# A change to a kernel

A Trainium2 kernel in raw Bass. Each change is traced through the code before it is run; then its result is given, and at the end why.

## The inputs

The reference program's inputs, by name, type and shape:

~~~text
x: float32 [1250, 512]
src: int32 [20000]
dst: int32 [20000]
edge_weight: float32 [20000]
node_vec1: float32 [1250, 1]
L0_gnn_W: float32 [512, 512]
L1_gnn_f_w1: float32 [64, 16]
L1_gnn_f_b1: float32 [16]
L1_gnn_f_w2: float32 [16, 16]
L1_gnn_f_b2: float32 [16]
L1_gnn_s1_w: float32 [4, 16, 512]
L1_gnn_s1_b: float32 [4, 512]
L1_gnn_b1_w: float32 [4, 16, 512]
L1_gnn_b1_b: float32 [4, 512]
L1_gnn_wq: float32 [4, 512, 512]
L1_gnn_bq: float32 [4, 512]
L1_gnn_wk: float32 [4, 512, 512]
L1_gnn_bk: float32 [4, 512]
L1_gnn_wv: float32 [4, 512, 512]
L1_gnn_bv: float32 [4, 512]
L1_gnn_wo: float32 [4, 512, 512]
L1_gnn_bo: float32 [4, 512]
L1_gnn_s2_w: float32 [4, 16, 512]
L1_gnn_s2_b: float32 [4, 512]
L1_gnn_b2_w: float32 [4, 16, 512]
L1_gnn_b2_b: float32 [4, 512]
L1_gnn_m_w1: float32 [4, 512, 512]
L1_gnn_m_b1: float32 [4, 512]
L1_gnn_m_w2: float32 [4, 512, 512]
L1_gnn_m_b2: float32 [4, 512]
L2_gnn_eps: float32 [1]
L2_gnn_W1: float32 [512, 512]
L2_gnn_b1: float32 [512]
L2_gnn_gamma1: float32 [512]
L2_gnn_beta1: float32 [512]
L2_gnn_W2: float32 [512, 512]
L2_gnn_b2: float32 [512]
L2_gnn_gamma2: float32 [512]
L2_gnn_beta2: float32 [512]
L3_gnn_Ws: float32 [8, 512, 64]
L3_gnn_Wb: float32 [8, 64]
L3_gnn_a_w: float32 [8, 128]
L3_gnn_a_b: float32 [8]
~~~

## The kernel

This version passes the check below. Parts that the changes do not touch are left out, as marked.

~~~python
from contextlib import ExitStack
import numpy as np
import concourse.bass as bass
from concourse import mybir
ALU = mybir.AluOpType
ACT = mybir.ActivationFunctionType
AX = mybir.AxisListType
F32 = mybir.dt.float32
F32R = mybir.dt.float32r
BF16 = mybir.dt.bfloat16
F16 = mybir.dt.float16
I32 = mybir.dt.int32
NODES, DIM, EDGES = 1250, 512, 20000
# ... lines 14 to 24 stand in the diff
MASKED = -1.0e30
EPS = 1e-5
LAYERS1, HEADS1, HDIM1 = 4, 4, 128
COND, FREQS = 16, 32
# ... lines 29 to 31 left out
def packer(nc, start):
    at = [start]
    def place(name, shape, dtype):
        size = int(np.prod(shape[1:])) * (2 if dtype in (BF16, F16) else 4)
        t = nc.alloc_sbuf_tensor_at(name, shape, dtype, offset=SBUF_BASE + at[0])
        at[0] += -(-size // 32) * 32
        return t
    return place
def edge_bands(nc, fx, psum, src, dst, weight, count_rows, x):
    with ExitStack() as ctx:
        def sem(name):
            return ctx.enter_context(nc.semaphore(name))
        place = packer(nc, WORK1)
        rows_i = place("edge_rows_int", [128, 2, 2, TILE], I32)
# ... lines 46 to 68 stand in the diff
        count_src, weight_src, ident, ones = fx.count_src, fx.weight_src, fx.ident, fx.ones
        loaded = sem("edges_loaded")
        x_loaded = sem("x_loaded")
        consts = sem("constants_ready")
        floats = sem("edge_floats_ready")
        turned = sem("edges_turned")
        spread = sem("extremes_spread")
        colsok = sem("edge_columns_ready")
# ... lines 77 to 97 stand in the diff
            for a, v in enumerate((src, dst)):
                r = v.rearrange("(t e) -> t e", e=TILE)
                sp.dma_start(rows_i[:, a, 0, :], r[0:128, :]).then_inc(loaded, 16)
                sp.dma_start(rows_i[0:32, a, 1, :], r[128:ETILES, :]).then_inc(loaded, 16)
            r = weight.rearrange("(t e) -> t e", e=TILE)
# ... lines 103 to 118 stand in the diff
            pool.wait_ge(consts, 1)
            pool.affine_select(out=ident[:, :], in_=ident[:, :], compare_op=ALU.not_equal, fill=1.0,
                               base=0, pattern=[[-1, 128]], channel_multiplier=1).then_inc(consts, 1)
# ... lines 122 to 139 stand in the diff
            def step(ins):
                steps[0] += 1
                ins.then_inc(own, 1)
                dve.wait_ge(own, steps[0])
# ... lines 144 to 153 left out
            dve.wait_ge(consts, 6)
            for c, n in ((0, 128), (1, 32)):
                for e in range(2):
                    v.tensor_scalar(ext_b[0:n, e, c, :], ones[0:n, 0:BANDS], ext[0:n, e, c:c + 1], None,
                                    ALU.mult).then_inc(spread, 1)
            v.tensor_copy(ids[:, :], ids_i[:, :])
# ... lines 160 to 175 stand in the diff
            h = hit[0:BANDS]
            step(v.tensor_scalar(h[:, 0, :], high, band_at[0:BANDS, 0:1], None, ALU.is_ge))
            step(v.scalar_tensor_tensor(h[:, 1, :], low, band_at[0:BANDS, 1:2], h[:, 0, :], ALU.is_le, ALU.mult))
            step(v.tensor_tensor(h[:, 0, :], h[:, 1, :], up[0:BANDS, 1, :], ALU.mult))
# ... lines 180 to 187 stand in the diff
            for k in range(2):
                step(v.tensor_copy(row[0:1, k, :], psum[0:1, 5 * BANK + 64 * k:5 * BANK + 64 * k + BANDS]))
            step(v.tensor_tensor(row[0:1, 2, :], row[0:1, 1, :], row[0:1, 0, :], ALU.subtract))
            step(v.memset(row[0:1, 3, :], 1.0))
# ... lines 192 to 227 stand in the diff
            pe.wait_ge(floats, 6)
            for a in range(3):
                pe.transpose(psum[0:TILE, a * BANK:a * BANK + 128], rows_f[:, a, 0, :], ident[:, :]).then_inc(turned, 1)
                pe.transpose(psum[0:TILE, a * BANK + 128:a * BANK + ETILES], rows_f[0:32, a, 1, :],
                             ident[0:32, 0:32]).then_inc(turned, 1)
            pe.wait_ge(spread, 4)
            for e in range(2):
                for c, n in ((0, 128), (1, 32)):
                    pe.matmul(psum[0:BANDS, (3 + e) * BANK + 128 * c:(3 + e) * BANK + 128 * c + n], ext_b[0:n, e, c, :],
                              ident[0:n, 0:n], start=True, stop=True).then_inc(spread, 1)
            pe.wait_ge(spanned, 1)
            for k in range(2):
                mm = pe.matmul(psum[0:1, 5 * BANK + 64 * k:5 * BANK + 64 * k + BANDS], span[0:BANDS, k:k + 1],
                               ident[0:BANDS, 0:BANDS], start=True, stop=True)
# ... lines 242 to 311 stand in the diff
SLOT_A_AT = TURNED_AT + 2 * PLANE
SLOT_B_AT = SLOT_A_AT + PLANE
VALUES_AT = SLOT_B_AT + 4 * 5024
WORK_AT = VALUES_AT + TILES * DIM * 4
WORK_SIZE = 33280
HEADW_AT = WORK_AT + WORK_SIZE
CONDS_AT = HEADW_AT + 8192
FIXED_AT = CONDS_AT + 5024 + 4096 + 4096 + 4096
LAST_AT = WORK_AT + TILES * DIM * 4 + 640
ROW_TAIL = 2 * CHUNKS * DIM * 4
PI = float(np.pi)
class LastWeights:
    def __init__(self, nc):
        place = packer(nc, WORK_AT + TILES * DIM * 4)
# ... lines 326 to 330 left out
        place = packer(nc, LAST_AT)
        self.w_sb = place("projection_weights", [128, CHUNKS, DIM], F32)
        self.row_b = place("projection_bias_row", [128, DIM], F32)
class Fixed:
# ... lines 335 to 340 stand in the diff
        self.tiny = place("log_floor", [128, 1], F32)
        self.stats = place("norm_stats", [128, 2, 6], F32)
        self.moments = place("norm_moments", [128, 2, 2], F32)
# ... lines 344 to 349 left out
        self.nodes = packer(nc, WORK_AT)("nodes", [128, TILES, DIM], F32)
        self.count_src = packer(nc, LOGS_AT)("counts", [128, TILES, WIDE], F32)
        self.count_dst = packer(nc, LOGS_AT)("counts_by_target", [128, TILES, WIDE], F32)
        self.before = packer(nc, HEADW_AT)("layer_input", [128, TILES, DIM], F32)
        self.weight_src = packer(nc, TURNED_AT)("weights", [128, TILES, WIDE], F32)
        self.cond = packer(nc, CONDS_AT)("condition_parts", [96, NODES], F32R)
def wait_apart(eng, fx, sem, value):
    eng.wait_ge(sem, value)
    eng.sem_inc(fx.passed, 1)
def norm_stats(dve, fx, at, rows, own, own_value, var_ready):
    dve.bn_stats(fx.stats[0:TILE, at, :], rows).then_inc(own, 1)
    wait_apart(dve, fx, own, own_value)
    dve.bn_aggr(fx.moments[0:TILE, at, :], fx.stats[0:TILE, at, :]).then_inc(var_ready, 1)
def norm_std(nc, fx, at, std_ready):
    nc.scalar.activation(fx.std[0:TILE, at:at + 1], fx.moments[0:TILE, at, 1:2], ACT.Sqrt,
                         bias=fx.eps[0:TILE, :]).then_inc(std_ready, 1)
def norm_rows(dve, fx, at, out, rows, own, own_value):
    dve.reciprocal(fx.rstd[0:TILE, at:at + 1], fx.std[0:TILE, at:at + 1]).then_inc(own, 1)
    dve.wait_ge(own, own_value)
    return dve.tensor_scalar(out, rows, fx.moments[0:TILE, at, 0:1], fx.rstd[0:TILE, at:at + 1],
                             ALU.subtract, ALU.mult)
def log_counts(dve, counts, logs, scale, ready, own, steps):
    steps[0] += 1
    dve.tensor_scalar(counts, counts, 0.0, MASKED, ALU.is_equal, ALU.mult).then_inc(own, 1)
    dve.wait_ge(own, steps[0])
    dve.scalar_tensor_tensor(counts, logs, scale, counts, ALU.mult, ALU.add).then_inc(ready, 1)
def first_layer(nc, fx, psum, w0, noise, f_w1, f_b1, f_w2, f_b2, bq, bk, b1):
    with ExitStack() as ctx:
        def sem(name):
            return ctx.enter_context(nc.semaphore(name))
        place = packer(nc, TURNED_AT + TILES * WIDE * 4)
        sum_t = place("edge_sums_turned", [128, CHUNKS, NODES], F32)
        w_sb = place("first_weight", [128, CHUNKS, DIM], F32)
        place = packer(nc, VALUES_AT)
# ... lines 384 to 386 left out
        plain = place("condition_plain", [96, NODES], F32)
        logs = packer(nc, WORK_AT + TILES * DIM * 4)("plain_logs", [128, 2, NODES], F32)
        place = packer(nc, HEADW_AT)
# ... lines 390 to 417 left out
        def _(sp):
            sp.wait_ge(zeroed, 2)
            sp.dma_start(phase[:, :], noise.rearrange("n a -> a n").broadcast_to([2 * FREQS, NODES])).then_inc(n_loaded, 16)
# ... lines 421 to 431 left out
        def _(pool):
# ... lines 433 to 436 left out
            pool.iota(lane_i[:, :], [[0, 1]], base=0, channel_multiplier=1).then_inc(zeroed, 1)
        @block.vector
        def _(dve):
            steps = [0]
            def step(ins):
                steps[0] += 1
                ins.then_inc(own, 1)
                dve.wait_ge(own, steps[0])
# ... lines 445 to 469 left out
            for i in range(TILES + 1):
                if i < TILES:
                    row = fx.nodes[0:TILE, i, :]
                    dve.wait_ge(prod, i + 1)
                    dve.scalar_tensor_tensor(row, psum[0:TILE, (6 + i % 2) * BANK:(7 + i % 2) * BANK], 0.0, row,
                                             ALU.max, ALU.add).then_inc(added, 1)
                    dve.wait_ge(added, i + 1)
                    norm_stats(dve, fx, i % 2, row, stat_own, i + 1, var_ready)
                if i >= 1:
                    row = fx.nodes[0:TILE, i - 1, :]
# ... lines 480 to 482 left out
        def _(act):
# ... lines 484 to 489 left out
            nc.scalar.activation(plain[:, :], psum[0:96, 3 * BANK:3 * BANK + NODES], ACT.Identity, bias=fb2[:, :]).then_inc(cond_ready, 1)
# ... lines 491 to 540 left out
def second_layer(nc, fx, psum, spill, count_rows, wq, wk, wv, wo, m1, m2, bv, bo, b2, s1, sb1, t1, tb1, s2, sb2, t2, tb2):
    with ExitStack() as ctx:
        def sem(name):
            return ctx.enter_context(nc.semaphore(name))
        place = packer(nc, TURNED_AT)
        y_h = place("turned_high", [128, CHUNKS, NODES], F32R)
        y_l = place("turned_low", [128, CHUNKS, NODES], F32R)
        place = packer(nc, SLOT_A_AT)
# ... lines 549 to 551 left out
        place = packer(nc, SLOT_B_AT)
        wb = [place(f"slot_b_{p}", [128, CHUNKS, DIM], F32R) for p in ("high", "low")]
        row_b = place("slot_b_bias_row", [128, DIM], F32)
        place = packer(nc, SLOT_B_AT)
        qk = [[place(f"{w}_{p}", [128, NODES], F32R) for p in ("high", "low")] for w in ("queries", "keys")]
        place = packer(nc, VALUES_AT)
# ... lines 558 to 560 left out
        place = packer(nc, WORK_AT + TILES * DIM * 4)
# ... lines 562 to 564 left out
        place = packer(nc, WORK_AT)
# ... lines 566 to 571 left out
        place = packer(nc, CONDS_AT + 5024)
# ... lines 573 to 576 left out
        def sem(name):
            return ctx.enter_context(nc.semaphore("L1_" + name))
# ... lines 579 to 640 left out
        def cols(t):
# ... lines 642 to 646 left out
        def row_scores(dve, scores, i, T, scale):
            p = fx.peak[0:TILE, i % 2]
            dve.tensor_tensor_reduce(prob[0:TILE, i % 2, :], scores, fx.count_src[0:TILE, i, 0:NODES], scale, MASKED,
                                     ALU.add, ALU.max, p[:, 0:1]).then_inc(scored, 1)
            dve.wait_ge(scored, T + 1)
            dve.tensor_scalar(p[:, 1:2], p[:, 0:1], MASKED * 1e-5, -1.0, ALU.max, ALU.mult).then_inc(peaked, 1)
# ... lines 653 to 660 left out
        def _(sp):
# ... lines 662 to 665 left out
            def rows_of(w, b, c):
                return w[bass.ds(b, 1), c * 128:(c + 1) * 128, :].rearrange("a p n -> (a p) n")
            def head_of(w, b, h):
                return w[bass.ds(b, 1), :, h * HDIM1:(h + 1) * HDIM1].rearrange("a (c p) n -> p (a c) n", p=128)
            def condition(b, mats, ph):
                if ph == 1:
                    sp.wait_ge(conds_ready, 2 * b + 1)
                for k, (w, bias) in enumerate(mats):
                    sp.dma_start(raw[0:COND, k, :], w[bass.ds(b, 1)].rearrange("a c n -> (a c) n")).then_inc(raw_loaded, 16)
                    sp.dma_start(raw[COND:COND + 1, k, :], bias[bass.ds(b, 1), :]).then_inc(raw_loaded, 16)
# ... lines 676 to 681 stand in the diff
                    weight(b, i, rows_of(wv, b, i))
                bias_row(row_b, bv, b)
                for i in (0, 1):
                    weight(b, 4 + i, head_of((wq, wk)[i], b, 0))
                sp.wait_ge(y_ready, 20 * b + 10)
                sp.dma_start(spill[bass.ds(b, 1)].rearrange("a (t p) d -> p (a t) d", p=TILE), fx.nodes[0:TILE]).then_inc(x_spilled, 16)
# ... lines 688 to 699 left out
                for k, t in enumerate((0, TILES // 2)):
                    sp.dma_start(fx.nodes[0:TILE, t:t + TILES // 2],
                                 spill[bass.ds(b, 1), t * TILE:(t + TILES // 2) * TILE].rearrange("a (t p) d -> p (a t) d", p=TILE)).then_inc(x_back[k], 16)
# ... lines 703 to 712 left out
            sp.dma_start(fx.count_dst[0:TILE, :, 0:NODES],
                         count_rows[0:NODES, :].rearrange("(t p) s -> p t s", p=TILE)).then_inc(counts_loaded, 16)
# ... lines 715 to 719 left out
        def _(pool):
            def split(b, i, high, low):
# ... lines 722 to 727 left out
                nc.gpsimd.tensor_tensor(low, st, high.bitcast(F32), ALU.subtract).then_inc(w_ready, 1)
            def condition(b, ph):
                if ph == 1:
                    wait_apart(pool, fx, raw_loaded, 64 * (2 * b + ph + 1))
                    nc.gpsimd.tensor_copy(sw[64:96], raw[:, :, :]).then_inc(cond_own, 1)
                    wait_apart(pool, fx, cond_own, 4 * b + 2 * ph + 1)
                    nc.gpsimd.tensor_copy(sw[0:32], raw[:, :, :]).then_inc(cond_own, 1)
# ... lines 735 to 740 stand in the diff
            with pool.Fori(0, LAYERS1) as b:
                condition(b, 0)
                for i in range(4):
                    split(b, i, wa[0][:, i, :], wa[1][:, i, :])
                for i in (0, 1):
                    split(b, 4 + i, hw[:, 0, i], hw[:, 1, i])
                pool.wait_ge(bias_loaded, 48 * b + 16)
                for i in range(TILES + 1):
                    if i < TILES:
                        pool.wait_ge(v_copied, 10 * b + i + 1)
                        nc.gpsimd.tensor_tensor(vf[0:TILE, i % 2, :], vf[0:TILE, i % 2, :], row_b[0:TILE, :],
                                                ALU.add).then_inc(v_sum, 1)
                    if i >= 1:
                        t = i - 1
                        pool.wait_ge(v_high, 10 * b + t + 1)
                        nc.gpsimd.tensor_tensor(v_l[0:TILE, t, :], vf[0:TILE, t % 2, :], v_h[0:TILE, t, :],
                                                ALU.subtract).then_inc(v_low, 1)
                for h in range(HEADS1):
                    for j in range(TILES):
# ... lines 760 to 763 left out
                        nc.gpsimd.tensor_scalar(mass_diag[0:TILE, j % 2, :], fx.ident[0:TILE, 0:TILE],
                                                fx.mass[0:TILE, j, 2:3], None, ALU.mult).then_inc(diagonal, 1)
# ... lines 766 to 773 left out
                for i in range(12, 16):
                    pool.wait_ge(split_high, 24 * b + i + 1)
                    nc.gpsimd.tensor_tensor(wb[1][:, i - 12, :], stage[:, i % 2, :], wb[0][:, i - 12, :].bitcast(F32),
                                            ALU.subtract).then_inc(w_ready, 1)
                pool.wait_ge(bias_loaded, 48 * b + 32)
                for t in range(TILES):
                    if t % (TILES // 2) == 0:
                        pool.wait_ge(x_back[2 * t // TILES], 16 * b + 16)
                    nc.gpsimd.tensor_tensor(fx.nodes[0:TILE, t, :], fx.nodes[0:TILE, t, :], row_b[0:TILE, :],
                                            ALU.add).then_inc(x_biased, 1)
# ... lines 784 to 790 left out
                for t in range(TILES):
                    pool.wait_ge(y_ready, 20 * b + 10 + t + 1)
                    nc.gpsimd.tensor_tensor(fx.nodes[0:TILE, t, :], fx.nodes[0:TILE, t, :], row_a[0:TILE, :],
                                            ALU.add).then_inc(x2_biased, 1)
# ... lines 795 to 797 left out
        def _(pe):
# ... lines 799 to 813 left out
            def rows_product(t, n, weights, split=None, attended=None):
                for c in range(CHUNKS):
                    if split is not None:
                        pe.wait_ge(w_ready, split + c + 1)
# ... lines 818 to 827 left out
            with pe.Fori(0, LAYERS1) as b:
# ... lines 829 to 874 left out
                def turn(h, j):
                    pe.wait_ge(exped, 40 * b + 10 * h + j + 1)
                    for u in range(3):
                        U = 3 * j + u
                        if h > 0 or U >= 3:
                            pe.wait_ge(pt_low, 120 * b + 30 * h + U - 2)
# ... lines 881 to 884 left out
                def mass_on_rows(h, j):
# ... lines 886 to 888 left out
                    pe.matmul(bank(6)[:, cols(j % 2)], fx.ones[0:TILE, :], mass_diag[0:TILE, j % 2, :], start=True,
                              stop=True, skip_group_check=True).then_inc(rows_prod, 1)
# ... lines 891 to 952 left out
        def _(act):
# ... lines 954 to 965 left out
            with act.Fori(0, LAYERS1) as b:
# ... lines 967 to 1002 left out
                for h in range(HEADS1):
                    more = h < HEADS1 - 1
                    for i in range(TILES + 2):
# ... lines 1006 to 1008 left out
                        if 1 <= i <= TILES:
                            j = i - 1
                            for u in range(3):
                                U = 3 * j + u
# ... lines 1013 to 1052 left out
        def _(dve):
# ... lines 1054 to 1080 left out
            with dve.Fori(0, LAYERS1) as b:
# ... lines 1082 to 1109 left out
                for h in range(HEADS1):
                    more = h < HEADS1 - 1
                    for i in range(TILES + 2):
# ... lines 1113 to 1124 left out
                        if 1 <= i <= TILES:
                            j = i - 1
                            for u in range(3):
                                U = 3 * j + u
# ... lines 1129 to 1155 left out
                for n in range(GROUPS):
                    dve.wait_ge(h_rows, 20 * b + 4 * n + 4)
                    at = slice(250 * n, 250 * n + 250)
# ... lines 1159 to 1167 left out
def third_layer(nc, fx, lw, psum, eps, w1, b1, g1, be1, w2, b2, g2, be2, ws, wb, a_w, a_b):
    with ExitStack() as ctx:
        def sem(name):
            return ctx.enter_context(nc.semaphore("L2_" + name))
        before = fx.before
        counts = fx.count_dst
        place = packer(nc, TURNED_AT)
        plane = [place(f"batch_plane_{k}", [128, CHUNKS, NODES], F32) for k in range(2)]
        place = packer(nc, SLOT_A_AT)
# ... lines 1177 to 1191 left out
        def region(c):
            return psum[:, (c % 2) * 3 * BANK:(c % 2) * 3 * BANK + NODES]
# ... lines 1194 to 1224 left out
        def _(dve):
            for i in range(TILES + 1):
                if i < TILES:
                    row = fx.nodes[0:TILE, i, :]
# ... lines 1229 to 1237 left out
                    at = counts[0:TILE, i, i * TILE:(i + 1) * TILE]
                    dve.tensor_tensor(at, at, diagonal[0:TILE, :], ALU.add).then_inc(diag_ready, 1)
                if i >= 1:
                    row = fx.nodes[0:TILE, i - 1, :]
# ... lines 1242 to 1244 left out
            for n in range(2 * CHUNKS):
                k, j = n // CHUNKS, n % CHUNKS
                u = plane[1 - k][:, j, :]
                at = n % 2
# ... lines 1249 to 1262 left out
            for i in range(TILES + 1):
                if i < TILES:
                    row = fx.nodes[0:TILE, i, :]
# ... lines 1266 to 1269 left out
                if i >= 1:
                    row = fx.nodes[0:TILE, i - 1, :]
# ... lines 1272 to 1332 left out
def fourth_layer(nc, fx, lw, psum, count_rows, out):
    with ExitStack() as ctx:
        def sem(name):
            return ctx.enter_context(nc.semaphore("L3_" + name))
        logs = fx.count_dst
        place = packer(nc, TURNED_AT)
# ... lines 1339 to 1342 left out
        after = LAST_AT
        place = packer(nc, after)
# ... lines 1345 to 1349 left out
        place = packer(nc, after + CHUNKS * DIM * 4 + DIM * 4)
        wf = place("projected_rows", [128, 2, DIM], F32)
        wide = place("source_vectors_spread", [128, HEADS3, 128], F32)
        plain = packer(nc, after + 18432)("plain_logs_by_target", [128, 2, NODES], F32)
        loaded, stored = sem("diagonal_loaded"), sem("stored")
# ... lines 1355 to 1364 left out
        half, summed, joined = sem("half_scaled"), sem("halves_joined"), sem("nodes_joined")
        stat_own, var_ready, std_ready = sem("stats_step"), sem("variance_ready"), sem("std_ready")
        rstd_own, normed = sem("rstd_step"), sem("normed")
        def region(c):
            return psum[:, (c % 2) * 3 * BANK:(c % 2) * 3 * BANK + NODES]
        def bank(n):
            return psum[:, n * BANK:(n + 1) * BANK]
        def cols(t):
# ... lines 1373 to 1391 left out
        def _(sp):
            for t in range(TILES):
                at = slice(t * TILE, (t + 1) * TILE)
                sp.dma_start(logs[0:TILE, t, at], count_rows[at, at]).then_inc(loaded, 16)
            parts = ((0, TILES // 2), (TILES // 2, TILES - 2), (TILES - 2, TILES))
# ... lines 1397 to 1403 left out
        def _(pool):
# ... lines 1405 to 1411 left out
            def step(h, i, first, last):
                T = 10 * h + i
                five_back = behind(h, i, 5, first, last)
                if not last:
                    if not first or i >= 2:
                        wait_apart(pool, fx, scored, T - 1)
                    nc.gpsimd.tensor_tensor(offset[0:TILE, i % 2, :], logs[0:TILE, i, 0:NODES],
                                            spread[0:TILE, bass.ds(h, 1), :].rearrange("p a n -> p (a n)"),
                                            ALU.add).then_inc(offset_ready, 1)
                if five_back:
                    hh, j = five_back
                    wait_apart(pool, fx, summed, T - 4)
                    at = fx.nodes[0:TILE, j, bass.ds(hh * HDIM3, HDIM3)]
                    nc.gpsimd.tensor_tensor(at, at, part[0:TILE, j, :], ALU.add).then_inc(joined, 1)
            run_heads(pool, step)
        @block.vector
        def _(dve):
# ... lines 1429 to 1447 left out
            def step(h, i, first, last):
                T = 10 * h + i
                one, two_back, four_back = (behind(h, i, k, first, last) for k in (1, 2, 4))
                p = fx.peak[0:TILE, i % 2]
                if not last:
                    dve.wait_ge(offset_ready, T + 1)
                    wait_apart(dve, fx, bent, T + 1)
                    dve.tensor_tensor_reduce(prob[0:TILE, i % 2, :], prob[0:TILE, i % 2, :], offset[0:TILE, i % 2, :], 1.0,
                                             MASKED, ALU.add, ALU.max, p[:, 0:1]).then_inc(scored, 1)
                if one:
                    m = fx.mass[0:TILE, one[1]]
                    dve.wait_ge(exped, T)
                    dve.tensor_scalar(m[:, 1:2], m[:, 0:1], 1e-30, None, ALU.max).then_inc(mass_own, 1)
                if not last:
                    dve.wait_ge(scored, T + 1)
                    dve.tensor_scalar(p[:, 1:2], p[:, 0:1], MASKED * 1e-5, -1.0, ALU.max, ALU.mult).then_inc(peaked, 1)
                if one:
                    dve.wait_ge(mass_own, T)
                    dve.reciprocal(m[:, 2:3], m[:, 1:2]).then_inc(inverted, 1)
                if four_back:
                    j = four_back[1]
                    dve.wait_ge(half, T - 3)
                    dve.scalar_tensor_tensor(part[0:TILE, j, :], bank(j % 2)[0:TILE, 0:HDIM3], fx.mass[0:TILE, j, 2:3],
                                             part[0:TILE, j, :], ALU.mult, ALU.add).then_inc(summed, 1)
                if two_back:
                    j = two_back[1]
                    for u in range(3):
                        dve.wait_ge(p_high, 3 * T - 5 + u)
                        src, dst = unit_views(bank(BANKS[j % 2][u]), pt[1], u, j)
                        high = unit_views(bank(BANKS[j % 2][u]), pt[0], u, j)[1]
                        dve.tensor_tensor(dst, src, high, ALU.subtract).then_inc(p_low, 1)
            run_heads(dve, step)
            dve.wait_ge(joined, TILES * HEADS3)
            for i in range(TILES + 1):
                if i < TILES:
                    norm_stats(dve, fx, i % 2, fx.nodes[0:TILE, i, :], stat_own, i + 1, var_ready)
                if i >= 1:
                    row = fx.nodes[0:TILE, i - 1, :]
# ... lines 1486 to 1514 left out
            def step(h, i, first, last):
                T = 10 * h + i
                one, two_back, four_back = (behind(h, i, k, first, last) for k in (1, 2, 4))
                if four_back:
                    j = four_back[1]
                    if not first and not last and i >= 4:
                        act.wait_ge(joined, 10 * h if i == TILES - 1 else T - 13)
                    act.wait_ge(inverted, T - 3)
                    act.wait_ge(pv, T - 3)
                    nc.scalar.activation(part[0:TILE, j, :], bank(j % 2)[0:TILE, HDIM3:2 * HDIM3], ACT.Copy,
                                         scale=fx.mass[0:TILE, j, 2:3]).then_inc(half, 1)
                if two_back:
                    j = two_back[1]
                    for u in range(3):
                        act.wait_ge(p_turned, 3 * T - 5 + u)
                        src, dst = unit_views(bank(BANKS[j % 2][u]), pt[0], u, j)
                        nc.scalar.activation(dst, src, ACT.Copy).then_inc(p_high, 1)
                if not last:
                    if i == 0:
                        wait_apart(act, fx, slope_ready, h + 1)
                    nc.scalar.activation(prob[0:TILE, i % 2, :], slope[0:TILE, bass.ds(h % 2, 1), :].rearrange("p a n -> p (a n)"),
                                         ACT.Relu, bias=target[0:TILE, i, bass.ds(h, 1)]).then_inc(bent, 1)
                if one:
                    j = one[1]
                    act.wait_ge(peaked, T)
                    nc.scalar.activation(prob[0:TILE, j % 2, :], prob[0:TILE, j % 2, :], ACT.Exp,
                                         bias=fx.peak[0:TILE, j % 2, 1:2], accum_out=fx.mass[0:TILE, j, 0:1]).then_inc(exped, 1)
                if not last and i == 5:
                    nxt = (h + 1) % HEADS3
                    nc.scalar.activation(slope[0:TILE, bass.ds((h + 1) % 2, 1), :], spread[0:TILE, bass.ds(nxt, 1), :],
                                         ACT.Copy, scale=-0.8).then_inc(slope_ready, 1)
# ... lines 1546 to 1591 left out
            def step(h, i, first, last):
                T = 10 * h + i
                one, two_back = behind(h, i, 1, first, last), behind(h, i, 2, first, last)
                if one:
                    j = one[1]
                    pe.wait_ge(exped, T)
                    if not first or j >= 2:
                        pe.wait_ge(p_low, 3 * T - 6)
                    for u in range(3):
                        for d in range(4 * u, min(4 * u + 4, TILES)):
                            mm = pe.transpose(bank(BANKS[j % 2][u])[0:TILE, cols(d - 4 * u)], prob[0:TILE, j % 2, cols(d)],
                                              fx.ident[0:TILE, 0:TILE])
                        mm.then_inc(p_turned, 1)
                if two_back:
                    hh, j = two_back
                    pe.wait_ge(p_low, 3 * T - 3)
                    if not first or j >= 2:
                        pe.wait_ge(summed, T - 3)
                    for d in range(TILES):
                        both = values[0:TILE, d, bass.ds(hh, 1), :, :].rearrange("p a k n -> p (a k n)")
                        for k in range(2):
                            mm = pe.matmul(bank(j % 2)[0:TILE, 0:2 * HDIM3], pt[k][0:TILE, j % 2, d, :], both,
                                           start=(d == 0 and k == 0), stop=(d == TILES - 1 and k == 1))
                    mm.then_inc(pv, 1)
# ... lines 1616 to 1622 left out
def graph_network(nc, t, out):
    fx = Fixed(nc)
    lw = LastWeights(nc)
    psum = nc.alloc_psum_tensor("psum", [128, 8 * BANK], F32)
    spill = nc.dram_tensor("block_inputs_kept", [LAYERS1, NODES, DIM], F32, kind="Internal").ap()
    count_rows = nc.dram_tensor("counts_kept", [WIDE, NODES], F32, kind="Internal").ap()
# ... lines 1629 to 1655 left out
~~~

## The check

Each version is built for the chip and then run in the instruction-level simulator with its race detector on. The run must end, and the outputs must be finite and agree with the reference within bounds. A version can fail by a data race, a semaphore race, a deadlock, NaN or inf, wrong values, a read of memory that it has not written, or a refusal by the build. The simulator fills memory that was never written with NaN and refuses most reads of bytes that still belong to an earlier tile.

## Change 1, to the kernel above

~~~diff
--- before.py
+++ after.py
@@ -14,11 +14,12 @@
 TILE = 125
 TILES = NODES // TILE
 ETILES = EDGES // TILE
-PAIRS = ETILES // 2
-SETS = 2
+SETS = 4
 BAND = 32
 BANDS = -(-NODES // BAND)
 WIDE = BANDS * BAND
+SPAN = 4
+GROUPS0 = BANDS // SPAN
 CHUNKS = DIM // 128
 BANK = 512
 CUTS = [(0, 512), (512, 1024), (1024, NODES)]
@@ -46,23 +47,23 @@
         rows_w = place("edge_rows_weight", [128, 2, TILE], F32)
         rows_f = place("edge_rows_float", [128, 3, 2, TILE], F32)
         cols = place("edge_columns", [128, 3, ETILES], F32)
-        parts = place("weight_parts", [128, ETILES, 3], BF16)
+        parts = place("unit_and_weight_parts", [128, ETILES, SPAN], BF16)
         rest = place("weight_rest", [128, 2, ETILES], F32)
         tail = packer(nc, HEADW_AT)
         ids_i = tail("node_ids_int", [128, WIDE], I32)
         ids = place("node_ids", [128, WIDE], F16)
-        onehot = place("onehot_source", [128, SETS, 2, NODES], BF16)
-        station = place("onehot_band", [128, SETS, 2, 4, BAND], BF16)
-        bands = place("band_products", [128, 2, NODES], F32)
-        split = tail("band_weight_parts", [128, 2, TILES, 3, BAND], F32)
-        pair = tail("band_weight_pair", [128, 2, TILES, BAND], F32)
+        onehot = place("onehot_source", [128, SETS, NODES], BF16)
+        station = place("onehot_band", [128, SETS, SPAN, BAND], BF16)
+        split = place("band_weight_parts", [128, 2, TILES, 3, BAND], F32)
+        pair = place("band_weight_pair", [128, 2, TILES, BAND], F32)
+        kept = packer(nc, CONDS_AT + 5024)("counts_by_target_rows", [128, 2, NODES], F32)
         ext = place("tile_extremes", [128, 2, 2], F32)
         ext_b = place("tile_extremes_spread", [128, 2, 2, BANDS], F32)
         hit = place("band_meets_tile", [128, 3, ETILES], F32)
         band_at = place("band_start", [128, 2], F32)
         band_at_i = place("band_start_int", [128, 1], I32)
-        up = place("pair_number_up", [128, 2, ETILES], F32)
-        up_i = place("pair_number_int", [128, ETILES], I32)
+        up = place("tile_number_up", [128, 2, ETILES], F32)
+        up_i = place("tile_number_int", [128, ETILES], I32)
         span = place("band_span_columns", [128, 4], F32)
         row = place("band_span_rows", [1, 6, BANDS], F32)
         row_i = place("band_span_registers", [1, 3, BANDS], I32)
@@ -77,21 +78,19 @@
         own = sem("vector_setup_step")
         spanned = sem("spans_turned")
         ready = sem("spans_ready")
-        band_half = sem("onehot_band_plain")
         oh_ready = sem("onehots_ready")
         oh_free = sem("onehots_used")
         band_copied = sem("band_copied")
-        turn = sem("band_turned")
-        unturn = sem("turned_copied")
+        turn = sem("counts_turned")
+        unturn = sem("turned_counts_copied")
         summed = sem("weights_summed")
-        stored = [sem(f"counts_stored_{s}") for s in range(2)]
-        def region(s):
-            return psum[:, s * 3 * BANK:s * 3 * BANK + NODES]
-        def unit(v):
-            return psum[:, (6 + v % 2) * BANK:(7 + v % 2) * BANK]
+        def region(b):
+            return psum[0:TILE, (b % 2) * 3 * BANK:(b % 2) * 3 * BANK + TILES * SPAN * BAND]
+        def unit(u):
+            return psum[:, (6 + u % 2) * BANK:(7 + u % 2) * BANK]
         def load(eng, what, b):
-            return eng.value_load(row_i[0:1, what, bass.ds(b, 1)], min_val=(0, 1, 0)[what],
-                                  max_val=(BANDS + 1) * PAIRS)
+            return eng.value_load(row_i[0:1, what, b:b + 1], min_val=(0, 1, 0)[what],
+                                  max_val=(BANDS + 1) * ETILES)
         block = ctx.enter_context(nc.Block())
         @block.sync
         def _(sp):
@@ -103,16 +102,10 @@
             sp.dma_start(rows_w[:, 0, :], r[0:128, :]).then_inc(loaded, 16)
             sp.dma_start(rows_w[0:32, 1, :], r[128:ETILES, :]).then_inc(loaded, 16)
             sp.dma_start(fx.nodes[0:TILE], x.rearrange("(t p) d -> p t d", p=TILE)).then_inc(x_loaded, 16)
-            def store(i):
-                for s in range(2):
-                    b = 2 * i + s
-                    sp.wait_ge(band_copied, b + 1)
-                    sp.dma_start(count_rows[bass.ds(b * BAND, BAND), :], bands[0:BAND, s, :]).then_inc(stored[s], 16)
-            with sp.Fori(0, BANDS // 2) as i:
-                store(i)
+            for q in range(GROUPS0):
+                sp.wait_ge(unturn, 3 * q + 3)
+                sp.dma_start(count_rows[q * 128:(q + 1) * 128, :], kept[:, q % 2, :]).then_inc(fx.counts_kept, 16)
             sp.wait_ge(x_loaded, 16)
-            for s in range(2):
-                sp.wait_ge(stored[s], 16 * (BANDS // 2))
         @block.gpsimd
         def _(pool):
             pool.memset(ident[:, :], 0.0).then_inc(consts, 1)
@@ -122,18 +115,17 @@
             pool.memset(ones[:, :], 1.0).then_inc(consts, 1)
             pool.iota(ids_i[:, :], [[1, WIDE]], base=0, channel_multiplier=0).then_inc(consts, 1)
             pool.iota(band_at_i[:, :], [[0, 1]], base=0, channel_multiplier=BAND).then_inc(consts, 1)
-            pool.iota(up_i[:, :], [[1, PAIRS], [0, 2]], base=0, channel_multiplier=0).then_inc(consts, 1)
-            pool.memset(pair[0:1, 0, 0, 0:1], 0.0).then_inc(summed, 2)
-            pool.wait_ge(summed, 2)
-            with pool.Fori(0, BANDS // 2) as i:
-                for s in range(2):
-                    b = 2 * i + s
-                    pool.wait_ge(unturn, 3 * b + 3)
-                    nc.gpsimd.tensor_tensor(pair[0:TILE, s], split[0:TILE, s, :, 0, :], split[0:TILE, s, :, 1, :],
-                                            ALU.add).then_inc(summed, 1)
-                    pool.wait_ge(summed, 2 * b + 3)
-                    nc.gpsimd.tensor_tensor(weight_src[0:TILE, :, bass.ds(b * BAND, BAND)], pair[0:TILE, s],
-                                            split[0:TILE, s, :, 2, :], ALU.add).then_inc(summed, 1)
+            pool.iota(up_i[:, :], [[1, ETILES]], base=0, channel_multiplier=0).then_inc(consts, 1)
+            for b in range(BANDS):
+                k = b % 2
+                pool.wait_ge(band_copied, 2 * b + 2)
+                if b >= 2:
+                    pool.wait_ge(summed, 2 * b - 2)
+                nc.gpsimd.tensor_tensor(pair[0:TILE, k], split[0:TILE, k, :, 0, :], split[0:TILE, k, :, 1, :],
+                                        ALU.add).then_inc(summed, 1)
+                pool.wait_ge(summed, 2 * b + 1)
+                nc.gpsimd.tensor_tensor(weight_src[0:TILE, :, b * BAND:(b + 1) * BAND], pair[0:TILE, k],
+                                        split[0:TILE, k, :, 2, :], ALU.add).then_inc(summed, 1)
         @block.vector
         def _(dve):
             steps = [0]
@@ -160,16 +152,17 @@
             step(v.tensor_copy(band_at[:, 0:1], band_at_i[:, :]))
             v.tensor_scalar(band_at[:, 1:2], band_at[:, 0:1], float(BAND - 1), None, ALU.add)
             v.tensor_scalar(up[:, 0, :], up_i[:, :], 1.0, None, ALU.add)
-            step(v.tensor_scalar(up[:, 1, :], up_i[:, :], -1.0, float(PAIRS), ALU.mult, ALU.add))
+            step(v.tensor_scalar(up[:, 1, :], up_i[:, :], -1.0, float(ETILES), ALU.mult, ALU.add))
             dve.wait_ge(turned, 6)
             for a in range(3):
                 step(v.tensor_copy(cols[0:TILE, a, :], psum[0:TILE, a * BANK:a * BANK + ETILES]))
             w, r = cols[0:TILE, 2, :], rest[0:TILE]
-            step(v.tensor_copy(parts[0:TILE, :, 0], w))
-            step(v.tensor_tensor(r[:, 0, :], w, parts[0:TILE, :, 0], ALU.subtract))
-            step(v.tensor_copy(parts[0:TILE, :, 1], r[:, 0, :]))
-            step(v.tensor_tensor(r[:, 1, :], r[:, 0, :], parts[0:TILE, :, 1], ALU.subtract))
-            step(v.tensor_copy(parts[0:TILE, :, 2], r[:, 1, :]))
+            v.memset(parts[0:TILE, :, 0], 1.0)
+            step(v.tensor_copy(parts[0:TILE, :, 1], w))
+            step(v.tensor_tensor(r[:, 0, :], w, parts[0:TILE, :, 1], ALU.subtract))
+            step(v.tensor_copy(parts[0:TILE, :, 2], r[:, 0, :]))
+            step(v.tensor_tensor(r[:, 1, :], r[:, 0, :], parts[0:TILE, :, 2], ALU.subtract))
+            step(v.tensor_copy(parts[0:TILE, :, 3], r[:, 1, :]))
             dve.wait_ge(spread, 8)
             low = psum[0:BANDS, 3 * BANK:3 * BANK + ETILES]
             high = psum[0:BANDS, 4 * BANK:4 * BANK + ETILES]
@@ -180,8 +173,8 @@
             step(v.tensor_tensor(h[:, 2, :], h[:, 1, :], up[0:BANDS, 0, :], ALU.mult))
             step(v.tensor_reduce(span[0:BANDS, 2:3], h[:, 0, :], AX.X, ALU.max))
             step(v.tensor_reduce(span[0:BANDS, 3:4], h[:, 2, :], AX.X, ALU.max))
-            step(v.tensor_scalar(span[0:BANDS, 2:3], span[0:BANDS, 2:3], -1.0, float(PAIRS), ALU.mult, ALU.add))
-            step(v.tensor_scalar(span[0:BANDS, 0:1], span[0:BANDS, 2:3], float(PAIRS - 2), None, ALU.min))
+            step(v.tensor_scalar(span[0:BANDS, 2:3], span[0:BANDS, 2:3], -1.0, float(ETILES), ALU.mult, ALU.add))
+            step(v.tensor_scalar(span[0:BANDS, 0:1], span[0:BANDS, 2:3], float(ETILES - 2), None, ALU.min))
             step(v.tensor_scalar(span[0:BANDS, 2:3], span[0:BANDS, 0:1], 2.0, None, ALU.add))
             v.tensor_tensor(span[0:BANDS, 1:2], span[0:BANDS, 2:3], span[0:BANDS, 3:4], ALU.max).then_inc(spanned, 1)
             dve.wait_ge(spanned, 3)
@@ -192,36 +185,27 @@
             step(v.tensor_tensor_scan(row[0:1, 4, :], row[0:1, 3, :], row[0:1, 2, :], 0.0, ALU.mult, ALU.add))
             step(v.tensor_tensor(row[0:1, 5, :], row[0:1, 4, :], row[0:1, 2, :], ALU.subtract))
             step(v.tensor_tensor(row[0:1, 2, :], row[0:1, 5, :], row[0:1, 0, :], ALU.subtract))
-            step(v.tensor_scalar(row[0:1, 2, :], row[0:1, 2, :], float(PAIRS), None, ALU.add))
+            step(v.tensor_scalar(row[0:1, 2, :], row[0:1, 2, :], float(ETILES), None, ALU.add))
             step(v.tensor_copy(row_i[0:1, 0, :], row[0:1, 5, :]))
             step(v.tensor_copy(row_i[0:1, 1, :], row[0:1, 4, :]))
             step(v.tensor_copy(row_i[0:1, 2, :], row[0:1, 2, :]))
             v.memset(row[0:1, 3, :], 1.0).then_inc(ready, 1)
-            with dve.Fori(0, BANDS // 2) as i:
-                begin = load(dve, 0, 2 * i)
-                for s in range(2):
-                    b = 2 * i + s
-                    end, skew = load(dve, 1, b), load(dve, 2, b)
-                    with dve.Fori(begin, end) as n:
-                        at = n % SETS
-                        t = 2 * nc.s_assert_within(n + PAIRS - skew, 0, PAIRS - 1,
-                                                   skip_runtime_bounds_check_because="n runs over the pairs of the band")
-                        plain = station[0:TILE, bass.ds(at, 1), :, 0, :].rearrange("p a q j -> p (a q) j")
-                        dve.wait_ge(oh_free, n + 1)
-                        v.tensor_tensor(plain, ids[0:TILE, bass.ds(b * BAND, BAND)].unsqueeze(1).broadcast_to([TILE, 2, BAND]),
-                                        cols[0:TILE, 1, bass.ds(t, 2)].unsqueeze(2).broadcast_to([TILE, 2, BAND]),
-                                        ALU.is_equal).then_inc(band_half, 1)
-                        v.tensor_scalar(onehot[0:TILE, bass.ds(at, 1), 0, :], ids[0:TILE, 0:NODES],
-                                        cols[0:TILE, 0, bass.ds(t, 1)], None, ALU.is_equal).then_inc(oh_ready, 1)
-                        dve.wait_ge(band_half, n + 1)
-                        v.tensor_tensor(
-                            station[0:TILE, bass.ds(at, 1), :, 1:4, :].rearrange("p a q k j -> p (a q) k j"),
-                            plain.unsqueeze(2).broadcast_to([TILE, 2, 3, BAND]),
-                            parts[0:TILE, bass.ds(t, 2), :].unsqueeze(3).broadcast_to([TILE, 2, 3, BAND]),
-                            ALU.mult).then_inc(oh_ready, 1)
-                        v.tensor_scalar(onehot[0:TILE, bass.ds(at, 1), 1, :], ids[0:TILE, 0:NODES],
-                                        cols[0:TILE, 0, bass.ds(t + 1, 1)], None, ALU.is_equal).then_inc(oh_ready, 1)
-                    begin = end
+            begin = load(dve, 0, 0)
+            for b in range(BANDS):
+                end, skew = load(dve, 1, b), load(dve, 2, b)
+                with dve.Fori(begin, end) as n:
+                    at = n % SETS
+                    t = nc.s_assert_within(n + ETILES - skew, 0, ETILES - 1,
+                                           skip_runtime_bounds_check_because="n runs over the tiles of the band")
+                    dve.wait_ge(oh_free, n + 1)
+                    v.scalar_tensor_tensor(station[0:TILE, bass.ds(at, 1), :, :].rearrange("p a k j -> p (a k) j"),
+                                           ids[0:TILE, b * BAND:(b + 1) * BAND].unsqueeze(1).broadcast_to([TILE, SPAN, BAND]),
+                                           cols[0:TILE, 1, bass.ds(t, 1)],
+                                           parts[0:TILE, bass.ds(t, 1), :].rearrange("p a k -> p (a k)").unsqueeze(2).broadcast_to([TILE, SPAN, BAND]),
+                                           ALU.is_equal, ALU.mult).then_inc(oh_ready, 1)
+                    v.tensor_scalar(onehot[0:TILE, bass.ds(at, 1), :].rearrange("p a n -> p (a n)"), ids[0:TILE, 0:NODES],
+                                    cols[0:TILE, 0, bass.ds(t, 1)], None, ALU.is_equal).then_inc(oh_ready, 1)
+                begin = end
         @block.tensor
         def _(pe):
             pe.wait_ge(consts, 3)
@@ -242,70 +226,61 @@
                 mm.then_inc(spanned, 1)
             pe.wait_ge(ready, 1)
             pe.wait_ge(oh_free, SETS)
-            def product(s, n, start):
+            def product(b, n, first):
                 at = n % SETS
-                for q in range(2):
-                    pe.wait_ge(oh_ready, 3 * n + 2 + q)
-                    for a, z in CUTS:
-                        mm = pe.matmul(region(s)[:, a:z], station[0:TILE, bass.ds(at, 1), q, :, :].rearrange("p a k j -> p (a k j)"),
-                                       onehot[0:TILE, bass.ds(at, 1), q, a:z], start=start and q == 0, stop=True,
-                                       skip_group_check=True)
+                pe.wait_ge(oh_ready, 2 * n + 2)
+                for k in range(TILES):
+                    mm = pe.matmul(region(b)[:, k * 128:(k + 1) * 128],
+                                   onehot[0:TILE, bass.ds(at, 1), k * TILE:(k + 1) * TILE].rearrange("p a n -> p (a n)"),
+                                   station[0:TILE, bass.ds(at, 1), :, :].rearrange("p a k j -> p (a k j)"),
+                                   start=first, stop=True, skip_group_check=True)
                 mm.then_inc(oh_free, 1)
-            def turn_band(b, s, first):
-                pe.wait_ge(band_copied, b + 1)
+            def turn_group(q):
+                pe.wait_ge(band_copied, 2 * SPAN * (q + 1))
                 for u in range(3):
-                    if u >= 2 or not first:
-                        pe.wait_ge(unturn, 3 * b + u - 1)
+                    U = 3 * q + u
+                    if U >= 2:
+                        pe.wait_ge(unturn, U - 1)
                     for j in range(4 * u, min(4 * u + 4, TILES)):
-                        mm = pe.transpose(unit(s + u)[0:TILE, (j % 4) * 128:(j % 4) * 128 + 128],
-                                          bands[:, s, j * TILE:(j + 1) * TILE], ident[:, :])
+                        mm = pe.transpose(unit(U)[:, (j % 4) * TILE:(j % 4 + 1) * TILE], count_src[0:TILE, j, q * 128:(q + 1) * 128],
+                                          ident[0:TILE, 0:TILE])
                     mm.then_inc(turn, 1)
-            def pair_of(i, first_pair):
-                begin = load(pe, 0, 2 * i)
-                for s in range(2):
-                    end = load(pe, 1, 2 * i + s)
-                    product(s, begin, True)
-                    if s == 1 or not first_pair:
-                        turn_band(2 * i + s - 1, 1 - s, first_pair)
-                    with pe.Fori(begin + 1, end) as n:
-                        product(s, n, False)
-                    begin = end
-            pair_of(0, True)
-            with pe.Fori(1, BANDS // 2) as i:
-                pair_of(i, False)
-            turn_band(BANDS - 1, 1, False)
+            begin = load(pe, 0, 0)
+            for b in range(BANDS):
+                end = load(pe, 1, b)
+                if b >= 2:
+                    pe.wait_ge(band_copied, 2 * b - 2)
+                product(b, begin, True)
+                if b % SPAN == 0 and b > 0:
+                    turn_group(b // SPAN - 1)
+                with pe.Fori(begin + 1, end) as n:
+                    product(b, n, False)
+                begin = end
+            turn_group(GROUPS0 - 1)
         @block.scalar
         def _(act):
             act.wait_ge(consts, 3)
             for k in range(SETS):
-                nc.scalar.activation(bands[0:1, 0, k:k + 1], ones[0:1, 0:1], ACT.Copy).then_inc(oh_free, 1)
+                nc.scalar.activation(split[0:1, 0, 0, 0, k:k + 1], ones[0:1, 0:1], ACT.Copy).then_inc(oh_free, 1)
             act.wait_ge(ready, 1)
-            def copy_units(b, s, wait_sums):
-                if wait_sums:
-                    act.wait_ge(summed, 2 * b)
+            def copy_group(q):
+                if q >= 2:
+                    act.wait_ge(fx.counts_kept, 16 * (q - 1))
                 for u in range(3):
-                    act.wait_ge(turn, 3 * b + u + 1)
-                    n = min(4, TILES - 4 * u)
-                    view = unit(s + u)[0:TILE, 0:n * 128].rearrange("p (j k d) -> p j k d", k=4, d=BAND)
-                    nc.scalar.activation(count_src[0:TILE, 4 * u:4 * u + n, bass.ds(b * BAND, BAND)], view[:, :, 0, :],
-                                         ACT.Copy)
-                    nc.scalar.activation(split[0:TILE, s, 4 * u:4 * u + n, :, :], view[:, :, 1:4, :],
-                                         ACT.Copy).then_inc(unturn, 1)
-            def pair_of(i, first_pair):
-                for s in range(2):
-                    b = 2 * i + s
-                    end = load(act, 1, b)
-                    if s == 1 or not first_pair:
-                        copy_units(b - 1, 1 - s, not first_pair)
-                    if not first_pair:
-                        act.wait_ge(stored[s], 16 * i)
-                        act.wait_ge(turn, 3 * b - 3)
-                    act.wait_ge(oh_free, end + SETS)
-                    nc.scalar.activation(bands[:, s, :], region(s), ACT.Copy).then_inc(band_copied, 1)
-            pair_of(0, True)
-            with act.Fori(1, BANDS // 2) as i:
-                pair_of(i, False)
-            copy_units(BANDS - 1, 1, True)
+                    U, n = 3 * q + u, min(4, TILES - 4 * u) * TILE
+                    act.wait_ge(turn, U + 1)
+                    nc.scalar.activation(kept[:, q % 2, 4 * u * TILE:4 * u * TILE + n], unit(U)[:, 0:n], ACT.Copy).then_inc(unturn, 1)
+            for b in range(BANDS):
+                end = load(act, 1, b)
+                if b % SPAN == 0 and b > 0:
+                    copy_group(b // SPAN - 1)
+                act.wait_ge(oh_free, end + SETS)
+                view = region(b).rearrange("p (j k d) -> p j k d", k=SPAN, d=BAND)
+                nc.scalar.activation(count_src[0:TILE, :, b * BAND:(b + 1) * BAND], view[:, :, 0, :], ACT.Copy).then_inc(band_copied, 1)
+                if b >= 2:
+                    act.wait_ge(summed, 2 * b - 2)
+                nc.scalar.activation(split[0:TILE, b % 2], view[:, :, 1:SPAN, :], ACT.Copy).then_inc(band_copied, 1)
+            copy_group(GROUPS0 - 1)
 PLANE = CHUNKS * NODES * 4
 LOGS_AT = 0
 TURNED_AT = LOGS_AT + TILES * WIDE * 4
@@ -335,6 +310,7 @@
     def __init__(self, nc):
         place = packer(nc, FIXED_AT)
         self.passed = nc.alloc_semaphore("waits_passed")
+        self.counts_kept = nc.alloc_semaphore("counts_kept")
         self.ident = place("identity", [128, 128], F32)
         self.ones = place("all_ones", [128, 128], F32)
         self.eps = place("norm_eps", [128, 1], F32)
@@ -676,6 +652,7 @@
             def bias_row(out, v, b):
                 sp.dma_start(out[:, :], v[bass.ds(b, 1), :].broadcast_to([128, DIM])).then_inc(bias_loaded, 16)
             sp.wait_ge(w_ready, 2)
+            sp.wait_ge(fx.counts_kept, 16 * GROUPS0)
             with sp.Fori(0, LAYERS1) as b:
                 condition(b, ((s1, sb1), (t1, tb1)), 0)
                 for i in range(4):
@@ -735,6 +712,7 @@
                 pool.wait_ge(cond_own, 4 * b + 2 * ph + 2)
                 nc.gpsimd.tensor_tensor(sw[32:64], raw[:, :, :], sw[0:32].bitcast(F32), ALU.subtract).then_inc(conds_ready, 1)
                 pool.wait_ge(conds_ready, 2 * b + ph + 1)
+            pool.wait_ge(fx.counts_kept, 16 * GROUPS0)
             pool.memset(raw[:, :, :], 0.0).then_inc(w_ready, 1)
             pool.memset(mass_diag[0:1, 0, 0:1], 0.0).then_inc(w_ready, 1)
             pool.wait_ge(w_ready, 2)
~~~

### Trace

1. Hunks in order.
 - Constants: PAIRS goes, SETS is 4, SPAN is 4, GROUPS0 is 10.
 - Buffers: parts [128,160,4]; onehot [128,4,1250]; station [128,4,4,32]; `bands` removed; split and pair move from `tail` to `place`; `kept` sits at CONDS_AT+5024.
 - Semaphores: `band_half` and `stored[s]` go; `fx.counts_kept` comes.
 - PSUM views: region(b) uses banks 0-2 or 3-5, and unit(u) uses banks 6-7.
 - sync: ten stores from `kept`.
 - gpsimd: unrolled sums.
 - vector: a unit column in parts, and two instructions per tile.
 - tensor: onehot becomes stationary, with ten matmuls per tile; turn_group is new.
 - scalar: copies go directly to count_src and split; copy_group is new.
 - Second layer: two waits on counts_kept.

2. Space. `kept` takes 2*1250*4 = 10000 bytes; FIXED_AT lies 12288 bytes past CONDS_AT+5024, so it fits. ids_i takes 5120 bytes of the 8192 at HEADW_AT. In WORK1, bands (10000) leaves, split (7680) and pair (2560) enter, and parts grows by 320: about 560 bytes more. WORK1 is in left-out lines, so the total cannot be formed.

3. Vector loop. Are the operands legal? The scalar_tensor_tensor output is [125,16 bytes-free view (k) 4,32] bf16. More exactly, it is [125,4,32]: ids broadcast over 4, a [125,1] scalar from cols, and parts broadcast over 32. Shapes agree and all are in SBUF. parts columns 1-3 are stepped. The memset of column 0 has no own wait, but a later step on the same engine and `ready` follow before use. Slot n%4 waits `oh_free` n+1: at n=0 the four scalar increments suffice; at n=4 the value 5 needs PE's first, which PE issues only after `wait_ge(oh_free, SETS)`. At tile n, oh_ready reaches 2n+2, matching PE's wait.

4. Tile index. t = n + ETILES - skew, and skew = start - begin + ETILES inverted through row 2 (scan minus length minus start, plus 160). With row2 = begin - start + 160, t = n - begin + start, which lies in 0..159. `min(ETILES-2)` keeps two tiles per band, so every band has at least a begin trip and one more.

5. PE and region reuse. Band 0 uses banks 0-2, band 1 banks 3-5. Band 2 waits `band_copied, 2*b - 2` = 2, which is band 0's two copies. Band 39 waits 76, which is bands 0..37. Scalar waits `oh_free, end + SETS`, so all products are complete before the read. Reads of region(b) and writes of region(b+1) touch different banks. That order holds.

6. split and pair. For band 2, scalar waits summed 2, and pool has then finished both sums of band 0. Pool waits band_copied 2b+2, then summed 2b+1 between its two adds. The removed initial summed increment of 2 is matched by the new numbers: 1, 2 for band 0, and 79, 80 for band 39.

7. Turning. turn_group(0) runs at b=4 after product(4, begin), waiting band_copied 8, which is bands 0..3. Scalar has done band 3 before copy_group(0), so no cycle appears. U=2 waits unturn 1, and U=29 waits 28. Four 125-column transposes fill 500 of 512 columns. The kept layout is 4u*125, and the last unit has n=250. The final group waits 80.

8. Does one semaphore suffice for the stores? `sp.wait_ge(unturn, 3 * q + 3)` lets store 1 issue without store 0 having completed. At q=2 scalar waits `counts_kept, 16 * (q - 1)` = 16 and overwrites kept[:,0]. Stores 0 and 1 both feed that semaphore. The Trainium skill's DMA page says that two DMAs in flight on one semaphore can fill the count before the earlier one has landed. Nothing printed orders store 0's finish before store 1's issue. The old code had `stored[s]` per slot. This is a real hole, possible on a schedule; four bands of work lie between the two stores. Later waits, 160 in full, are sound.

9. Accumulation. How do start flags meet the banks? Old: CUTS gave one matmul per bank. New: `region(b)[:, k * 128:(k + 1) * 128]` with `start=first` for each k. For b=0, n=begin: k=0 writes bank 0 columns 0-127 with start. k=1 then writes columns 128-255 of the same bank with start. The PSUM page of the Trainium skill says that `first_mm` clears the written bits of the whole 2 KiB bank over the quadrants written; both write partitions 0-124, so all four quadrants. After k=3 only columns 384-511 of bank 0 keep set bits. In bank 1 only k=7 survives (columns 896-1023), and in bank 2 (k=8,9) only k=9.

10. Next trip, n=begin+1, first=False. k=0 finds clear bits, so it overwrites: the product of tile begin is lost. The same happens for k=1,2,4,5,6,8. k=3,7,9 add properly. A middle trip n=begin+2 now finds all bits set and adds. At the last trip the region holds every tile but the first for seven of ten node tiles. By step 4 every band has at least two trips, so this happens in all 40 bands. skip_group_check only silences a check.

11. Consequence. Scalar copies the region to count_src and split, so counts and weights lack edges of each band's first tile for source nodes in those seven blocks. The numbers are finite: lost data, not NaN. Zero counts become MASKED in log_counts and change the attention. With about four to five tiles per band, a large part of the edges is missing, far above rounding.

12. Second layer. sp and pool wait 160 on counts_kept before reusing CONDS and raw. Readers of count_rows after the sp wait are ordered. Whether first_layer touches CONDS_AT+5024 before this stands partly in left-out lines.

13. Weighing. The cleared bits of steps 9-10 corrupt the counts on every schedule. The shared store semaphore of step 8 could be reported as a semaphore race. The forecast is finite wrong values, with the semaphore race as the main alternative.

Verdict before the run: it gives wrong values (chance of passing: 8 in 100).

### Result

The version failed with a semaphore race.

~~~text
SemaphoreRace: Activation (I-10691) waits for semaphore $101 counts_kept >= 16, which can be met by SP (I-108) (incremented it to 16) and also by SP (I-110) (incremented it to 32): on hardware the wait may pass after either.
~~~

## Trying a fix

Step 8 found it: Activation's `counts_kept` >= 16 counts SP I-108, which reaches 16; I-110, reaching 32, is ordered after neither. Each store must follow its predecessor's completion. Steps 9-10 hold too, so the patch also limits `start` to one matmul per bank.

~~~diff
--- before.py
+++ after.py
@@ -105,4 +105,6 @@
             for q in range(GROUPS0):
                 sp.wait_ge(unturn, 3 * q + 3)
+                if q >= 1:
+                    sp.wait_ge(fx.counts_kept, 16 * q)
                 sp.dma_start(count_rows[q * 128:(q + 1) * 128, :], kept[:, q % 2, :]).then_inc(fx.counts_kept, 16)
             sp.wait_ge(x_loaded, 16)
@@ -234,5 +236,5 @@
                                    onehot[0:TILE, bass.ds(at, 1), k * TILE:(k + 1) * TILE].rearrange("p a n -> p (a n)"),
                                    station[0:TILE, bass.ds(at, 1), :, :].rearrange("p a k j -> p (a k j)"),
-                                   start=first, stop=True, skip_group_check=True)
+                                   start=first and k % 4 == 0, stop=True, skip_group_check=True)
                 mm.then_inc(oh_free, 1)
             def turn_group(q):
~~~

Store q now follows all increments up to 16 * q, so Activation's wait has one meaning, with no cycle: store q - 1 needs nothing from store q. Clearing at k = 0, 4 and 8 lets the other seven first products overwrite and later tiles add. The sync block no longer waits for the last store, so left-out lines of `first_layer` may write over `kept`; the total of WORK1 is also unseen. Those are the main risks. Chance of passing: 70 in 100.

The patched version passed the check.

The run confirms that the patched version passes, though it was not run on a chip. The wait on 16 * q cures the race and gives up the overlap of neighbouring stores. That each store must follow its predecessor's completion holds only while both slots share one semaphore and Activation waits for `16 * (q - 1)` on it; a semaphore for each slot, as before the change, would not need it. The limited `start` cures the accumulation of steps 9 and 10 by the PSUM rule, but no run tested that hunk alone. The forecast's risk that `first_layer` writes over `kept` rested on left-out lines, and no fault appeared there.

## Why change 1 failed

The Trainium skill's page "DMA: Bandwidth & Descriptors" decides the case: up to sixteen DMA engines finish independently, so early increments of a later DMA can fill the count of an earlier one. Before the change, `stored[s]` gave each slot its own semaphore.

The second fault falls under the page "PSUM — Partial Sum Buffer": a start clears the bits of its whole bank. A chip is exposed to both faults (not run).

The trace in hindsight. Step 8 found the exact hole but called it "possible on a schedule", and step 13 ranked it below the accumulation fault and forecast finite wrong values. The detector asks whether the increment that the wait does not count is ordered after the wait or after the increments that it counts, and the printed code ordered store 1 after neither. Copy group 2 runs at b = 12, while wrong counts are judged only when the outputs are compared at the end.

Steps 9 and 10 hold by the zero-region rule, but the failing run stopped before showing it, and no run had that fault alone. The patched version lacks it.

Step 3's "[125,16 bytes-free view (k) 4,32]" is no shape; its corrected [125,4,32] is right. Step 4's first formula for skew has the sign turned: the code gives begin - start + ETILES, which the step then uses rightly. Two tiles per band come from adding 2.0 to the start and taking `ALU.max` with the end; the `ALU.min` only keeps both inside the 160 tiles.

To carry over. When per-slot DMA semaphores are merged into one, check for each intermediate wait that every increment it does not count is ordered after that wait or after the increments that it counts. Rank such an unordered pair, which the detector reports during the run, ahead of wrong values judged at the end.
